# A change to a kernel

A Trainium2 kernel in raw Bass. Each change is traced through the code before it is run; then its result is given, and at the end why.

## The inputs

From the reference program:

~~~python
kernel_name = 'mk_xattn_ffn_d1_seqx_r8_f7d8eb'
~~~

The reference program's inputs, by name, type and shape:

~~~text
x: float32 [32, 56, 128]
ctx_1024: float32 [32, 1500, 128]
mask_BxSxS2_bf1: bool [32, 56, 1500]
L0_xattn_Wk: float32 [128, 128]
L0_xattn_bk: float32 [128]
L0_xattn_Wq: float32 [128, 128]
L0_xattn_bq: float32 [128]
L0_xattn_Wv: float32 [128, 128]
L0_xattn_bv: float32 [128]
L0_xattn_Wo: float32 [128, 128]
L0_xattn_bo: float32 [128]
L0_ffn_gate_w: float32 [128, 8]
L0_ffn_gate_b: float32 [8]
L0_ffn_w1: float32 [8, 128, 512]
L0_ffn_b1: float32 [8, 512]
L0_ffn_w2: float32 [8, 512, 128]
L0_ffn_b2: float32 [8, 128]
~~~

## The kernel

This version passes the check below. Parts that the changes do not touch are left out, as marked.

~~~python
from contextlib import ExitStack
import numpy as np
import concourse.bass as bass
from concourse import mybir
B, S, S2, D = 32, 56, 1500, 128
H, HD = 16, 8
E, FF, TOP_K = 8, 512, 2
CAP = int(1.25 * B * S / E)
SLOT_TILE = 96
SLOT_TILES = 3
SLOTS = SLOT_TILE * SLOT_TILES
PAD = 64
PAIRS = B // 2
GP = 2
GROUPS = PAIRS // GP
GT = GP * 2 * PAD
KEYS = S + 1
HP = H // 2
VW = 2 * (HD + 1)
FC = FF // 128
REC = D + 2
N_DST = TOP_K * B * S
FAR = 8192.0
GONE = -1.0e30
PRODUCTS = 6
STACK_WRITES = 7
KQ = 4
KCH = 25
N_KCH = S2 // KQ // KCH
def wait(eng, sem, value):
    if isinstance(value, int) and value <= 0:
        return
    eng.wait_ge(sem, value)
def hold(eng, passed):
    eng.sem_inc(passed, 1)
def build(nc, x, ctx, mask, wk, bk, wq, bq, wv, bv, wo, bo, gate_w, gate_b, w1, b1, w2, b2, out):
    f32, bf16, i32, u8 = mybir.dt.float32, mybir.dt.bfloat16, mybir.dt.int32, mybir.dt.uint8
    ALU, ACT, X = mybir.AluOpType, mybir.ActivationFunctionType, mybir.AxisListType.X
    add, sub, mult = ALU.add, ALU.subtract, ALU.mult
    with ExitStack() as stack:
        def sb(name, shape, dt=f32):
            return stack.enter_context(nc.sbuf_tensor(name, shape, dt))
        def sem(name):
            return stack.enter_context(nc.semaphore(name))
        def dram(name, shape, dt=f32):
            return nc.dram_tensor(name, shape, dt, kind="Internal").ap()
# ... lines 47 to 54 left out
        before = sb("before", [128, 128], bf16)
        valid = sb("valid", [128, 128], bf16)
# ... lines 57 to 70 left out
        xs = sb("xs", [128, PAIRS, D])
        x2 = sb("x2", [128, PAIRS, D])
# ... lines 73 to 85 left out
        stat1, mv1 = sb("stat1", [128, GP, 6]), sb("mv1", [128, GP, 2])
        ve1, rs1, nb1 = (sb(n, [128, GP]) for n in ("ve1", "rs1", "nb1"))
        xn = sb("xn", [128, GP, D])
        frontT = sb("frontT", [128, 2, GT])
        qk = sb("qk", [128, 2, GT])
        rest = sb("rest", [128, 2, GT])
        parts = sb("parts", [128, 2, 3, GT], bf16)
# ... lines 93 to 102 left out
        stat2, mv2 = sb("stat2", [128, GP, 6]), sb("mv2", [128, GP, 2])
        ve2, rs2, nb2 = (sb(n, [128, GP]) for n in ("ve2", "rs2", "nb2"))
        xn2 = sb("xn2", [128, GP, D])
        rec = sb("rec", [128, TOP_K, GP, REC])
        xn2T = sb("xn2T", [128, GT])
        logit = sb("logit", [128, GP, E])
        lmax = sb("lmax", [128, GP])
        prob = sb("prob", [128, GP, E])
# ... lines 111 to 116 left out
        taken = sb("taken", [128, GP, E], bf16)
        earlier = sb("earlier", [128, GP, E], bf16)
# ... lines 119 to 134 left out
        bank = [stack.enter_context(nc.psum_tensor(f"bank{i}", [128, 512], f32)) for i in range(8)]
        score_b = [[bank[0], bank[1]], [bank[2], bank[0]]]
        probT_b = bank[4:6]
        post_b, front_b, mix_b = bank[3], bank[6], bank[7]
        av_p = mix_b[:, 0:HP * VW]
        post_p = post_b[:, 0:GT]
        gate_p = post_b[:, GT:GT + GP * E]
        rank_p = mix_b[:, HP * VW:HP * VW + GP * E]
# ... lines 143 to 146 left out
        passed = {n: sem(f"passed_{n}") for n in ("dve", "pool")}
        cleared, const_step, const_done, bias_step, bias_done = (
            sem(n) for n in ("cleared", "const_step", "const_done", "bias_step", "bias_done"))
# ... lines 150 to 152 left out
        stat1_d, mv1_d, ve1_d, rs1_d, nb1_d, xn_d = (
            sem(n) for n in ("stat1_d", "mv1_d", "ve1_d", "rs1_d", "nb1_d", "xn_d"))
        frontT_d, frontT_ev, qk_d, qk_ev = (sem(n) for n in ("frontT_d", "frontT_ev", "qk_d", "qk_ev"))
        hi_d, rest_d, mid_d, lo_d = (sem(n) for n in ("hi_d", "rest_d", "mid_d", "lo_d"))
        vT_d, vT_ev, v_d, vals_d = (sem(n) for n in ("vT_d", "vT_ev", "v_d", "vals_d"))
        score_d, max_d, sub_d, exp_d = (sem(n) for n in ("score_d", "max_d", "sub_d", "exp_d"))
        probT_d, probT_ev, av_d, rden_d, y_d = (sem(n) for n in ("probT_d", "probT_ev", "av_d", "rden_d", "y_d"))
        yT_d, yT_ev, o_d, xbo_d, x2_d = (sem(n) for n in ("yT_d", "yT_ev", "o_d", "xbo_d", "x2_d"))
        stat2_d, mv2_d, ve2_d, rs2_d, nb2_d, xn2_d = (
            sem(n) for n in ("stat2_d", "mv2_d", "ve2_d", "rs2_d", "nb2_d", "xn2_d"))
        xn2T_d, xn2T_ev, gate_d, lsub_d, lexp_d = (sem(n) for n in ("xn2T_d", "xn2T_ev", "gate_d", "lsub_d", "lexp_d"))
        route, weight_d, taken_d, earlier_d, rank_d, place, rec_free, rec_d, recw_d, slot_d, disp_out = (
            sem(n) for n in ("route", "weight_d", "taken_d", "earlier_d", "rank_d", "place", "rec_free", "rec_d", "recw_d", "slot_d",
                             "disp_out"))
# ... lines 167 to 175 left out
        def pipeline(eng, it):
            first, last = 2, GROUPS - 3
            for g in range(-3, first):
                it(g, g)
            with eng.Fori(first, last) as g:
                it(g, first)
            for g in range(last, GROUPS + 2):
                it(g, g)
        def stages(s):
            return (s + 3 < GROUPS, 0 <= s + 2 < GROUPS, 0 <= s + 1 < GROUPS, 0 <= s < GROUPS,
                    0 <= s - 1 < GROUPS, 0 <= s - 2)
# ... lines 187 to 213 left out
            def load_context(tile, signal, t):
                sp.dma_start(tile[:], ctx_tiles[:, bass.ds(GP * t, GP), :]).then_inc(signal, 16)
# ... lines 216 to 222 left out
            def load_rest():
                sp.dma_start(b1_s[:], b1).then_inc(wb_in, 16)
                sp.dma_start(b2_s[:], b2.rearrange("e d -> (e d)").partition_broadcast(128)
                             .rearrange("p (e d) -> p e d", e=E)).then_inc(wb_in, 16)
                for i in range(2):
                    sp.dma_start(w1_s[i][:], w1v[i]).then_inc(we_in[i], 16)
                    sp.dma_start(w2_s[i][:], w2v[i]).then_inc(we_in[i], 16)
                sp.dma_start(slots_d.rearrange("(p a) r -> p (a r)", p=128),
                             zeros[:, 0:E * SLOTS * REC // 128]).then_inc(zero_out, 16)
                sp.dma_start(choice_d.rearrange("(p a) r -> p (a r)", p=128), zeros).then_inc(zero_out, 16)
# ... lines 233 to 260 left out
            def load_expert(e, i, first):
                if not first:
                    sp.wait_ge(xgT_d, e - 1)
                    sp.wait_ge(wgt_d, e - 1)
                    sp.wait_ge(dst_d, e - 1)
                sp.dma_start(xg[i][:], slots_v[e]).then_inc(xg_in[i], 16)
                if not first:
                    sp.wait_ge(down_d, SLOT_TILES * (e - 1))
                    sp.dma_start(w1_s[i][:], w1v[e]).then_inc(we_in[i], 16)
                    sp.dma_start(w2_s[i][:], w2v[e]).then_inc(we_in[i], 16)
# ... lines 271 to 294 left out
        def _(pool):
# ... lines 296 to 317 left out
            with pool.If(flag > 0):
# ... lines 319 to 333 left out
                for w in range(KQ):
                    gp.tensor_tensor(mean[:], mean[:], quarter[:, w, :], add).then_inc(slow_step, 1)
                    pool.wait_ge(slow_step, N_KCH * KCH + 2 + w)
                gp.tensor_scalar(mean[:], mean[:], 1.0 / S2, None, mult).then_inc(slow_step, 1)
                pool.wait_ge(slow_step, N_KCH * KCH + 2 + KQ)
            pool.sem_inc(rec_free, 1)
            pool.dma_start(ctx_batches[:, S, :], mean[:]).then_inc(mean_out, 16)
            def it(g, s):
                norm, front, values, attn, router, dispatch = stages(s)
                if router:
                    pool.wait_ge(ve2_d, g)
                    gp.tensor_tensor(rs2[:], ve2[:], minus_half[:], ALU.pow).then_inc(rs2_d, 1)
                if front:
                    pool.wait_ge(hi_d, g + 3)
                    gp.tensor_tensor(rest[:], qk[:], parts[:, :, 0, :], sub).then_inc(rest_d, 1)
                if norm:
                    pool.wait_ge(ve1_d, g + 4)
                    gp.tensor_tensor(rs1[:], ve1[:], minus_half[:], ALU.pow).then_inc(rs1_d, 1)
                if front:
                    pool.wait_ge(mid_d, g + 3)
                    pool.wait_ge(rest_d, g + 3)
                    gp.tensor_tensor(parts[:, :, 2, :], rest[:], parts[:, :, 1, :], sub).then_inc(lo_d, 1)
                if dispatch:
                    pool.wait_ge(rec_d, 2 * (g - 1))
                    pool.wait_ge(recw_d, g - 1)
                    pool.wait_ge(slot_d, g - 1)
# ... lines 360 to 362 left out
                    for p in range(GP):
                        for k in range(TOP_K):
                            gp.indirect_dma_start(
                                out=slots_d, out_offset=bass.IndirectOffsetOnAxis(ap=slot_i[:, k, p:p + 1], axis=0),
                                in_=rec[:, k, p, :], in_offset=None, bounds_check=E * SLOTS - 1,
                                oob_is_err=False).then_inc(disp_out, 16)
                if front:
                    if s == -2:
                        pool.wait_ge(x_in, 32)
                        pool.wait_ge(bo_in, 16)
                    t = g + 2
                    gp.tensor_tensor(x2[:, bass.ds(GP * t, GP), :], xs[:, bass.ds(GP * t, GP), :],
                                     bo_s[:].unsqueeze(1).broadcast_to([128, GP, D]), add).then_inc(xbo_d, 1)
                if dispatch:
                    pool.wait_ge(disp_out, 64 * (g - 1))
                    pool.sem_inc(rec_free, 1)
            pipeline(pool, it)
            def send(e, i):
                if isinstance(e, int) and e == 0:
                    pool.wait_ge(zero_out, 16)
                pool.wait_ge(ow_d, e + 1)
                hold(pool, passed["pool"])
                for t in range(SLOT_TILES):
                    gp.indirect_dma_start(
                        out=choice_d, out_offset=bass.IndirectOffsetOnAxis(ap=dst_i[i][:, t:t + 1], axis=0),
                        in_=ow[i][:, t, :], in_offset=None, bounds_check=N_DST - 1,
                        oob_is_err=False).then_inc(comb_out[i], 16)
# ... lines 390 to 395 left out
        def _(act):
            sc = nc.scalar
            def it(g, s):
                norm, front, values, attn, router, dispatch = stages(s)
                def exponentials(p, i):
                    act.wait_ge(sub_d, 4 * g + 2 * p + i + 1)
                    heads = probs[p][:, 8 * i:8 * i + 8, 0:KEYS]
                    sc.activation(heads, heads, ACT.Exp).then_inc(exp_d, 1)
                def evacuate(p):
                    for i in range(2):
                        act.wait_ge(probT_d, 4 * g + 2 * p + i + 1)
                        sc.activation(probsT[p][:, 4 * i:4 * i + 4, :].rearrange("a h q -> a (h q)"), probT_b[i][:],
                                      ACT.Copy).then_inc(probT_ev, 1)
                def normalise(to, tiles, t, scale, shift, done):
                    for p in range(GP):
                        sc.activation(to[:, p, :], tiles[:, GP * t + p, :], ACT.Identity, bias=shift[:, p:p + 1],
                                      scale=scale[:, p:p + 1]).then_inc(done, 1)
                if router:
                    act.wait_ge(yT_d, g)
                    sc.activation(yT[:], post_p, ACT.Copy).then_inc(yT_ev, 1)
                if front:
                    act.wait_ge(frontT_d, g + 3)
                    sc.activation(frontT[:].rearrange("p a t -> p (a t)"), front_b[:], ACT.Copy).then_inc(frontT_ev, 1)
                if attn:
                    exponentials(0, 0)
                    exponentials(0, 1)
                if dispatch:
                    act.wait_ge(rec_free, g - 1)
                    act.wait_ge(xn2_d, GP * (g - 1))
                    sc.activation(rec[:, :, :, 0:D], xn2[:].unsqueeze(1).broadcast_to([128, TOP_K, GP, D]), ACT.Copy)\
                        .then_inc(rec_d, 1)
                    sc.activation(rec[:, :, :, D + 1], dest[:, :, bass.ds(GP * (g - 2), GP)], ACT.Copy)\
                        .then_inc(rec_d, 1)
                if attn:
                    evacuate(0)
                if front:
                    if s == -2:
                        act.wait_ge(bqs_done, 1)
                        act.wait_ge(w_in, 64)
                    act.wait_ge(qk_d, g + 3)
                    wait(act, lo_d, g + 2)
                    sc.activation(qk[:, 0, :], front_b[:, 0:GT], ACT.Identity, bias=bqs[:],
                                  scale=float(1.0 / np.sqrt(np.float32(HD)))).then_inc(qk_ev, 1)
                    sc.activation(qk[:, 1, :], front_b[:, GT:2 * GT], ACT.Identity, bias=bk_s[:])\
                        .then_inc(qk_ev, 1)
                    act.wait_ge(qk_ev, 2 * (g + 3))
                    wait(act, parts_out, 16 * STACK_WRITES * (g + 2))
                    sc.activation(parts[:, :, 0, :], qk[:], ACT.Copy).then_inc(hi_d, 1)
                if router:
                    act.wait_ge(nb2_d, g)
                    wait(act, xn2T_d, g - 1)
                    if dispatch:
                        act.wait_ge(rec_d, 2 * (g - 1) - 1)
                    normalise(xn2, x2, g - 1, rs2, nb2, xn2_d)
                if attn:
                    exponentials(1, 0)
                    exponentials(1, 1)
                if values:
                    act.wait_ge(vT_d, g + 2)
                    for n in range(2):
                        sc.activation(ctxvT[:, :, n, :], front_b[:, 0:GT].rearrange("p (b k) -> p b k", k=PAD),
                                      ACT.Copy).then_inc(vT_ev, 1)
                if router:
                    act.wait_ge(xn2T_d, g)
                    sc.activation(xn2T[:], post_p, ACT.Copy).then_inc(xn2T_ev, 1)
                if front:
                    act.wait_ge(rest_d, g + 3)
                    sc.activation(parts[:, :, 1, :], rest[:], ACT.Copy).then_inc(mid_d, 1)
                if attn:
                    evacuate(1)
                if router:
                    act.wait_ge(lsub_d, g)
                    sc.activation(prob[:], logit[:], ACT.Exp).then_inc(lexp_d, 1)
                if norm:
                    act.wait_ge(nb1_d, g + 4)
                    wait(act, frontT_d, g + 3)
                    normalise(xn, xs, g + 3, rs1, nb1, xn_d)
            pipeline(act, it)
            act.wait_ge(wb_in, 32)
            def expert(e, i):
                act.wait_ge(xgT_d, e + 1)
                sc.activation(xgT[i][:], probT_b[i][:, 0:SLOTS], ACT.Copy).then_inc(xgT_ev, 1)
                for f in (0, 2):
                    act.wait_ge(up_d, FC * e + f + 1)
                    sc.activation(hid[i][:, f, :], bank[f][:, 0:SLOTS], ACT.Relu, bias=b1_s[:, e, f:f + 1])\
                        .then_inc(hid_a, 1)
# ... lines 482 to 485 left out
        def _(dve):
# ... lines 487 to 524 left out
            def stats(t, tiles, stat, stat_d):
                for p in range(GP):
                    ve.bn_stats(stat[:, p, :], tiles[:, GP * t + p, :]).then_inc(stat_d, 1)
            def mean_variance(t, stat, mv, stat_d, mv_d):
                wait(dve, stat_d, GP * (t + 1))
                hold(dve, passed["dve"])
                for p in range(GP):
                    ve.bn_aggr(mv[:, p, :], stat[:, p, :]).then_inc(mv_d, 1)
            def add_eps(t, mv, vee, mv_d, ve_d):
                wait(dve, mv_d, GP * (t + 1))
                ve.tensor_scalar(vee[:], mv[:, :, 1], 1e-5, None, add).then_inc(ve_d, 1)
            def shift(t, mv, rs, nb, rs_d, nb_d):
                wait(dve, rs_d, t + 1)
                ve.scalar_tensor_tensor(nb[:], mv[:, :, 0], -1.0, rs[:], mult, mult).then_inc(nb_d, 1)
            def clear_buffers():
                dve.wait_ge(w_in, 64)
                ve.tensor_scalar(bqs[:], bq_s[:], float(1.0 / np.sqrt(np.float32(HD))), None, mult)\
                    .then_inc(bqs_done, 1)
                ve.memset(chosen[:], 0.0).then_inc(all_clear, 1)
                for p in range(GP):
                    ve.memset(probs[p][:], 0.0)
                ve.memset(earlier[:], 0.0).then_inc(cleared, 1)
                ve.memset(vals[:], 0.0).then_inc(cleared, 1)
                dve.wait_ge(cleared, 5)
                ve.memset(vals[0:PAD, :, :, HD], 1.0)
                ve.memset(vals[PAD:128, :, :, VW - 1], 1.0).then_inc(cleared, 1)
            def it(g, s):
                norm, front, values, attn, router, dispatch = stages(s)
                def maxima(p, i):
                    dve.wait_ge(score_d, 4 * g + 2 * p + i + 1)
                    ve.reduce_max(row_max[:, p, 8 * i:8 * i + 8],
                                  score_b[p][i][:].rearrange("q (h k) -> q h k", k=PAD)[:, :, 0:KEYS], X)\
                        .then_inc(max_d, 1)
                def less_maxima(p, i):
                    if i == 0:
                        wait(dve, probT_d, 4 * (g - 1) + 2 * p + 2)
                    dve.wait_ge(max_d, 4 * g + 2 * p + i + 1)
                    ve.tensor_tensor(probs[p][:, 8 * i:8 * i + 8, 0:KEYS],
                                     score_b[p][i][:].rearrange("q (h k) -> q h k", k=PAD)[:, :, 0:KEYS],
                                     row_max[:, p, 8 * i:8 * i + 8].unsqueeze(2).broadcast_to([128, 8, KEYS]), sub)\
                        .then_inc(sub_d, 1)
                def divide(p, t):
                    dve.wait_ge(av_d, 2 * t + p + 1)
                    heads = av_p.rearrange("q (h d) -> q h d", d=HD + 1)
                    ve.reciprocal(rden[:, p, :], heads[:, :, HD]).then_inc(rden_d, 1)
                    dve.wait_ge(rden_d, 2 * t + p + 1)
                    ve.tensor_tensor(y[:, p, :].rearrange("q (h d) -> q h d", d=HD), heads[:, :, 0:HD],
                                     rden[:, p, :].unsqueeze(2).broadcast_to([128, H, HD]), mult).then_inc(y_d, 1)
                def values_in(j):
                    if s == 0 and j == 0:
                        dve.wait_ge(wl_in, 80)
                    dve.wait_ge(v_d, g + 1)
                    wait(dve, av_d, 2 * g)
                    half = slice(PAD * j, PAD * (j + 1))
                    ve.tensor_tensor(
                        vals[half, :, :, (HD + 1) * j:(HD + 1) * j + HD],
                        front_b[half, :].rearrange("k (b h two d) -> k b h two d", b=2 * GP, two=2, d=HD)[:, :, :, j, :],
                        bv_s[half, :].rearrange("k (h two d) -> k h two d", two=2, d=HD)[:, :, j, :]
                        .unsqueeze(1).broadcast_to([PAD, 2 * GP, HP, HD]), add).then_inc(vals_d, 1)
                def per_tile(ap):
                    return ap.unsqueeze(2).broadcast_to([128, GP, E])
                def ranks():
                    t = g - 2
                    dve.wait_ge(rank_d, t + 1)
                    rank = rank_p.rearrange("q (p e) -> q p e", e=E)
                    ve.tensor_scalar(over[:], rank, CAP + 0.5, FAR, ALU.is_gt, mult).then_inc(place, 1)
                    ve.tensor_tensor(slot_e[:], rank, slot_base[:].unsqueeze(1).broadcast_to([128, GP, E]), add)\
                        .then_inc(place, 1)
                    ve.tensor_tensor(earlier[:, 0, :], earlier[:, 1, :], taken[:, 1, :], add).then_inc(earlier_d, 1)
                def slots_of_experts():
                    dve.wait_ge(place, 4 * (g - 2) + 2)
                    ve.tensor_tensor(slot_e[:], slot_e[:], over[:], add).then_inc(place, 1)
                def slots_of_choices():
                    dve.wait_ge(place, 4 * (g - 2) + 3)
                    ve.tensor_tensor(slot_k[:], onehot[:], slot_e[:].unsqueeze(1)
                                     .broadcast_to([128, TOP_K, GP, E]), mult).then_inc(place, 1)
                def slots():
                    dve.wait_ge(place, 4 * (g - 1))
                    dve.wait_ge(rec_free, g - 1)
                    dve.wait_ge(weight_d, g - 1)
                    ve.tensor_copy(rec[:, :, :, D], weight[:]).then_inc(recw_d, 1)
                    with nc.allow_low_precision(reason="slots are whole numbers, summed in float32"):
                        ve.reduce_sum(slot_i[:], slot_k[:], X).then_inc(slot_d, 1)
                def residual():
                    dve.wait_ge(o_d, g)
                    dve.wait_ge(xbo_d, g)
                    tiles = x2[:, bass.ds(GP * (g - 1), GP), :].rearrange("q p d -> q (p d)")
                    ve.tensor_tensor(tiles, tiles, post_p, add).then_inc(x2_d, 1)
                if router:
                    divide(1, g - 1)
                if s == -2:
                    clear_buffers()
                if attn:
                    values_in(0)
                    values_in(1)
                    maxima(0, 0)
                    less_maxima(0, 0)
                    maxima(0, 1)
                    less_maxima(0, 1)
                if router:
                    residual()
                if attn:
                    maxima(1, 0)
                if router:
                    dve.wait_ge(x2_d, g)
                    hold(dve, passed["dve"])
                    stats(g - 1, x2, stat2, stat2_d)
                if dispatch:
                    ranks()
                if router:
                    mean_variance(g - 1, stat2, mv2, stat2_d, mv2_d)
                if dispatch:
                    slots_of_experts()
                if router:
                    add_eps(g - 1, mv2, ve2, mv2_d, ve2_d)
                if attn:
                    less_maxima(1, 0)
                if dispatch:
                    slots_of_choices()
# ... lines 644 to 649 left out
                if attn:
                    less_maxima(1, 1)
                if norm:
                    stats(g + 3, xs, stat1, stat1_d)
                    mean_variance(g + 3, stat1, mv1, stat1_d, mv1_d)
                if attn:
                    divide(0, g)
                if norm:
                    add_eps(g + 3, mv1, ve1, mv1_d, ve1_d)
                    if not attn:
                        shift(g + 3, mv1, rs1, nb1, rs1_d, nb1_d)
                if router:
                    t = g - 1
                    steps = [0]
                    def step(ins):
                        steps[0] += 1
                        ins.then_inc(route, 1)
                    def after():
                        dve.wait_ge(route, ROUTE * t + steps[0])
                    dve.wait_ge(gate_d, g)
                    step(ve.tensor_tensor(logit[:], gate_p.rearrange("q (p e) -> q p e", e=E),
                                          gb_s[:].unsqueeze(1).broadcast_to([128, GP, E]), add))
                    after()
                    step(ve.reduce_max(lmax[:], logit[:], X))
                    after()
                    ve.tensor_tensor(logit[:], logit[:], per_tile(lmax[:]), sub).then_inc(lsub_d, 1)
                if norm and attn:
                    shift(g + 3, mv1, rs1, nb1, rs1_d, nb1_d)
                if router:
                    dve.wait_ge(lexp_d, g)
                    step(ve.reduce_sum(esum[:], prob[:], X))
                    after()
                    step(ve.reciprocal(esum[:], esum[:]))
                    after()
                    step(ve.tensor_tensor(prob[:], prob[:], per_tile(esum[:]), mult))
                    after()
                    hold(dve, passed["dve"])
                    for p in range(GP):
                        step(ve.max(top[:, p, :], prob[:, p, :]))
                    after()
                    hold(dve, passed["dve"])
                    for p in range(GP):
                        step(ve.max_index(top_i[:, p, :], top[:, p, :], prob[:, p, :]))
                    step(ve.tensor_tensor(topsum[:], top[:, :, 0], top[:, :, 1], add))
                    after()
                    step(ve.tensor_tensor(onehot[:], expert_no[:].unsqueeze(1).unsqueeze(1)
                                          .broadcast_to([128, TOP_K, GP, E]),
                                          top_i[:, :, 0:TOP_K].rearrange("q p k -> q k p").unsqueeze(3)
                                          .broadcast_to([128, TOP_K, GP, E]), ALU.is_equal))
                    step(ve.reciprocal(topsum[:], topsum[:]))
                    after()
                    ve.tensor_tensor(taken[:], onehot[:, 0], onehot[:, 1], add).then_inc(taken_d, 1)
                    ve.tensor_tensor(weight[:], top[:, :, 0:TOP_K].rearrange("q p k -> q k p"),
                                     topsum[:].unsqueeze(1).broadcast_to([128, TOP_K, GP]), mult).then_inc(weight_d, 1)
                    dve.wait_ge(taken_d, g)
                    wait(dve, earlier_d, 2 * t)
                    ve.tensor_tensor(earlier[:, 1, :], earlier[:, 0, :], taken[:, 0, :], add).then_inc(earlier_d, 1)
                    assert steps[0] == ROUTE, steps
            ROUTE = 12
            pipeline(dve, it)
            def weights_and_places(e, i, first=False):
                dve.wait_ge(xg_in[i], 8 * (e - i) + 16)
                if not first:
                    dve.wait_ge(comb_out[i], 8 * SLOT_TILES * (e - i))
                ve.tensor_copy(weight_s[i][:], xg[i][:, :, D]).then_inc(wgt_d, 1)
                ve.tensor_scalar(far_s[i][:], xg[i][:, :, D + 1], 0.5, FAR, ALU.is_lt, mult).then_inc(far_d, 1)
                dve.wait_ge(far_d, e + 1)
                ve.scalar_tensor_tensor(dst_i[i][:], xg[i][:, :, D + 1], -1.0, far_s[i][:], add, add).then_inc(dst_d, 1)
            def expert(e, i, more=True, first=False):
                for f in (1, 3):
                    dve.wait_ge(up_d, FC * e + f + 1)
# ... lines 721 to 750 left out
        def _(pe):
# ... lines 752 to 755 left out
            def it(g, s):
                norm, front, values, attn, router, dispatch = stages(s)
                def scores(p, i):
                    wait(pe, sub_d, 4 * g + ((0, -2), (-1, 1))[p][i])
                    rows = bias[:, GP * g + p, :].unsqueeze(1).broadcast_to([128, 8, PAD])
                    mm(score_b[p][i][:], ident_b[:], rows, start=True, stop=False, skip_group_check=True)
                    for h in range(8):
                        for j in range(2):
                            cols = slice(128 * p + PAD * j, 128 * p + PAD * (j + 1))
                            last = mm(score_b[p][i][PAD * j:PAD * (j + 1), PAD * h:PAD * (h + 1)],
                                      q6[:, 8 * i + h, cols], k6[:, 8 * i + h, cols], start=False, stop=True,
                                      skip_group_check=True)
                    last.then_inc(score_d, 1)
                def transpose_probs(p):
                    for i in range(2):
                        pe.wait_ge(exp_d, 4 * g + 2 * p + i + 1)
                        wait(pe, probT_ev, 4 * g + 2 * p + i - 1)
                        for h in range(4):
                            hp = 4 * i + h
                            last = tr(probT_b[i][:, 128 * h:128 * (h + 1)],
                                      probs[p][:, 2 * hp:2 * hp + 2, :].rearrange("q h k -> q (h k)"), ident[:])
                        last.then_inc(probT_d, 1)
                def mix_values(p):
                    pe.wait_ge(probT_ev, 4 * g + 2 * p + 2)
                    pe.wait_ge(vals_d, 2 * (g + 1))
                    wait(pe, y_d, 2 * g + p)
                    if dispatch:
                        pe.wait_ge(place, 4 * (g - 2) + 2)
                    for j in range(2):
                        for hp in range(HP):
                            last = mm(av_p[PAD * j:PAD * (j + 1), VW * hp:VW * (hp + 1)],
                                      probsT[p][:, hp, PAD * j:PAD * (j + 1)], vals[:, GP * p + j, hp, :],
                                      start=True, stop=True, skip_group_check=True)
                    last.then_inc(av_d, 1)
                if s == -2:
                    pe.wait_ge(w_in, 64)
                def transpose_to_post(tile):
                    for p in range(GP):
                        last = tr(post_p[:, 128 * p:128 * (p + 1)], tile[:, p, :], ident[:])
                    return last
                if attn:
                    if s == 0:
                        pe.wait_ge(bias_done, 1)
                        pe.wait_ge(cleared, 6)
                    pe.wait_ge(stacks_in, 32 * (g + 1))
                    scores(0, 0)
                if router:
                    pe.wait_ge(y_d, 2 * g)
                    transpose_to_post(y).then_inc(yT_d, 1)
                if attn:
                    scores(0, 1)
                if dispatch:
                    pe.wait_ge(earlier_d, 2 * (g - 2) + 1)
                    pe.wait_ge(y_d, 2 * g if attn else 2 * GROUPS)
                    mm(rank_p, before[:], taken[:].rearrange("q p e -> q (p e)"), start=True, stop=False)
                    mm(rank_p, valid[:], earlier[:].rearrange("q p e -> q (p e)"), start=False, stop=True)\
                        .then_inc(rank_d, 1)
                if front:
                    pe.wait_ge(xn_d, GP * (g + 3))
                    pe.wait_ge(ctxk_in, 16 * (g + 3))
                    wait(pe, vals_d, 2 * (g + 1))
                    for p in range(GP):
                        tr(front_b[:, 128 * p:128 * (p + 1)], xn[:, p, :], ident[:])
                        last = tr(front_b[:, GT + 128 * p:GT + 128 * (p + 1)], ctxk[:, p, :], ident[:])
                    last.then_inc(frontT_d, 1)
                if attn:
                    scores(1, 0)
# ... lines 823 to 829 left out
                    last.then_inc(o_d, 1)
                if attn:
                    scores(1, 1)
                if attn:
                    transpose_probs(0)
                if front:
                    pe.wait_ge(frontT_ev, g + 3)
                    mm(front_b[:, 0:GT], wq_s[:], frontT[:, 0, :], start=True, stop=True)
                    mm(front_b[:, GT:2 * GT], wk_s[:], frontT[:, 1, :], start=True, stop=True).then_inc(qk_d, 1)
                if attn:
                    mix_values(0)
                if router:
                    pe.wait_ge(xn2_d, GP * g)
                    transpose_to_post(xn2).then_inc(xn2T_d, 1)
                if attn:
                    transpose_probs(1)
                if values:
                    if front:
                        pe.wait_ge(qk_ev, 2 * (g + 3))
                    else:
                        wait(pe, vals_d, 2 * (g + 1))
                    pe.wait_ge(ctxv_in, 16 * (g + 2))
                    for p in range(GP):
                        last = tr(front_b[:, 128 * p:128 * (p + 1)], ctxv[:, p, :], ident[:])
                    last.then_inc(vT_d, 1)
                if router:
                    pe.wait_ge(xn2T_ev, g)
                    for p in range(GP):
                        last = mm(gate_p[:, E * p:E * (p + 1)], xn2T[:, 128 * p:128 * (p + 1)], gw_s[:],
                                  start=True, stop=True)
                    last.then_inc(gate_d, 1)
                if values:
                    if s == -1:
                        pe.wait_ge(wl_in, 80)
                    pe.wait_ge(vT_ev, 2 * (g + 2))
                    for b in range(2 * GP):
                        last = mm(front_b[:, D * b:D * (b + 1)], ctxvT[:, b, :, :].rearrange("c n k -> c (n k)"),
                                  wv_s[:], start=True, stop=True)
                    last.then_inc(v_d, 1)
                if attn:
                    mix_values(1)
            pipeline(pe, it)
            def transpose_slots(e, i):
                pe.wait_ge(xg_in[i], 8 * (e - i) + 16)
                wait(pe, xgT_ev, e - 1)
                for t in range(SLOT_TILES):
                    last = tr(probT_b[i][:, SLOT_TILE * t:SLOT_TILE * (t + 1)], xg[i][:, t, 0:D],
                              ident[0:SLOT_TILE, 0:SLOT_TILE])
                last.then_inc(xgT_d, 1)
            def expert(e, i, more):
                pe.wait_ge(we_in[i], 16 * (e - i) + 32)
                pe.wait_ge(xgT_ev, e + 1)
                wait(pe, hid_a, 2 * e)
                wait(pe, hid_v, 2 * e)
                for f in range(FC):
# ... lines 885 to 905 left out
def kernel(x, ctx_1024, mask_BxSxS2_bf1, L0_xattn_Wk, L0_xattn_bk, L0_xattn_Wq, L0_xattn_bq, L0_xattn_Wv,
# ... lines 907 to 910 left out
    def by_feature(a):
        a = np.asarray(a)
        return np.ascontiguousarray(a.reshape(*a.shape[:-1], H, HD).swapaxes(-1, -2).reshape(a.shape))
# ... lines 914 to 925 left out
    ins, feed = [], {}
    for name, a in arrays.items():
        a = np.ascontiguousarray(a)
        feed[f"{name}_in"] = a
        ins.append(nc.dram_tensor(f"{name}_in", a.shape, mybir.dt.from_np(a.dtype), kind="ExternalInput").ap())
    out = nc.dram_tensor("out", (B, S, D), mybir.dt.float32, kind="ExternalOutput").ap()
# ... lines 932 to 934 left out
~~~

## The check

Each version is built for the chip and then run in the instruction-level simulator with its race detector on. The run must end, and the outputs must be finite and agree with the reference within bounds. A version can fail by a data race, a semaphore race, a deadlock, NaN or inf, wrong values, a read of memory that it has not written, or a refusal by the build. The simulator fills memory that was never written with NaN and refuses most reads of bytes that still belong to an earlier tile. The race detector takes semaphore waits and drains, with what follows from them, as order. Queue order serves between TensorE's matmuls and transposes, except in the row-tile case below; on another engine it does not order a compute instruction's write after an earlier compute instruction's read, whatever the distance. It also counts as data races, when nothing orders them, two engines on one PSUM bank and 32-partition quadrant, reads included; two matmuls from different row tiles of one tiling mode into one bank and quadrant; and two Pool instructions in which different Q7 cores both read or both write the same 16 partitions, the cores being counted from each operand's start partition. A wait on an engine's compute instruction covers its earlier compute instructions. Most reads of SBUF or PSUM bytes last written under another tensor's name are refused, padding included.

## Change 1, to the kernel above

~~~diff
--- before.py
+++ after.py
@@ -343,16 +343,10 @@
                 if router:
                     pool.wait_ge(ve2_d, g)
                     gp.tensor_tensor(rs2[:], ve2[:], minus_half[:], ALU.pow).then_inc(rs2_d, 1)
-                if front:
-                    pool.wait_ge(hi_d, g + 3)
-                    gp.tensor_tensor(rest[:], qk[:], parts[:, :, 0, :], sub).then_inc(rest_d, 1)
                 if norm:
                     pool.wait_ge(ve1_d, g + 4)
+                    wait(pool, xn_d, GP * (g + 3))
                     gp.tensor_tensor(rs1[:], ve1[:], minus_half[:], ALU.pow).then_inc(rs1_d, 1)
-                if front:
-                    pool.wait_ge(mid_d, g + 3)
-                    pool.wait_ge(rest_d, g + 3)
-                    gp.tensor_tensor(parts[:, :, 2, :], rest[:], parts[:, :, 1, :], sub).then_inc(lo_d, 1)
                 if dispatch:
                     pool.wait_ge(rec_d, 2 * (g - 1))
                     pool.wait_ge(recw_d, g - 1)
@@ -366,6 +360,13 @@
                                 out=slots_d, out_offset=bass.IndirectOffsetOnAxis(ap=slot_i[:, k, p:p + 1], axis=0),
                                 in_=rec[:, k, p, :], in_offset=None, bounds_check=E * SLOTS - 1,
                                 oob_is_err=False).then_inc(disp_out, 16)
+                if front:
+                    pool.wait_ge(hi_d, g + 3)
+                    gp.tensor_tensor(rest[:], qk[:], parts[:, :, 0, :], sub).then_inc(rest_d, 1)
+                if front:
+                    pool.wait_ge(mid_d, g + 3)
+                    pool.wait_ge(rest_d, g + 3)
+                    gp.tensor_tensor(parts[:, :, 2, :], rest[:], parts[:, :, 1, :], sub).then_inc(lo_d, 1)
                 if front:
                     if s == -2:
                         pool.wait_ge(x_in, 32)
@@ -413,12 +414,6 @@
                 if router:
                     act.wait_ge(yT_d, g)
                     sc.activation(yT[:], post_p, ACT.Copy).then_inc(yT_ev, 1)
-                if front:
-                    act.wait_ge(frontT_d, g + 3)
-                    sc.activation(frontT[:].rearrange("p a t -> p (a t)"), front_b[:], ACT.Copy).then_inc(frontT_ev, 1)
-                if attn:
-                    exponentials(0, 0)
-                    exponentials(0, 1)
                 if dispatch:
                     act.wait_ge(rec_free, g - 1)
                     act.wait_ge(xn2_d, GP * (g - 1))
@@ -426,8 +421,23 @@
                         .then_inc(rec_d, 1)
                     sc.activation(rec[:, :, :, D + 1], dest[:, :, bass.ds(GP * (g - 2), GP)], ACT.Copy)\
                         .then_inc(rec_d, 1)
+                if front:
+                    act.wait_ge(frontT_d, g + 3)
+                    sc.activation(frontT[:].rearrange("p a t -> p (a t)"), front_b[:], ACT.Copy).then_inc(frontT_ev, 1)
+                if attn:
+                    exponentials(0, 0)
+                    exponentials(0, 1)
                 if attn:
                     evacuate(0)
+                if attn:
+                    exponentials(1, 0)
+                    exponentials(1, 1)
+                if router:
+                    act.wait_ge(nb2_d, g)
+                    wait(act, xn2T_d, g - 1)
+                    if dispatch:
+                        act.wait_ge(rec_d, 2 * (g - 1) - 1)
+                    normalise(xn2, x2, g - 1, rs2, nb2, xn2_d)
                 if front:
                     if s == -2:
                         act.wait_ge(bqs_done, 1)
@@ -442,30 +452,21 @@
                     wait(act, parts_out, 16 * STACK_WRITES * (g + 2))
                     sc.activation(parts[:, :, 0, :], qk[:], ACT.Copy).then_inc(hi_d, 1)
                 if router:
-                    act.wait_ge(nb2_d, g)
-                    wait(act, xn2T_d, g - 1)
-                    if dispatch:
-                        act.wait_ge(rec_d, 2 * (g - 1) - 1)
-                    normalise(xn2, x2, g - 1, rs2, nb2, xn2_d)
-                if attn:
-                    exponentials(1, 0)
-                    exponentials(1, 1)
+                    act.wait_ge(xn2T_d, g)
+                    sc.activation(xn2T[:], post_p, ACT.Copy).then_inc(xn2T_ev, 1)
+                if attn:
+                    evacuate(1)
                 if values:
                     act.wait_ge(vT_d, g + 2)
                     for n in range(2):
                         sc.activation(ctxvT[:, :, n, :], front_b[:, 0:GT].rearrange("p (b k) -> p b k", k=PAD),
                                       ACT.Copy).then_inc(vT_ev, 1)
                 if router:
-                    act.wait_ge(xn2T_d, g)
-                    sc.activation(xn2T[:], post_p, ACT.Copy).then_inc(xn2T_ev, 1)
+                    act.wait_ge(lsub_d, g)
+                    sc.activation(prob[:], logit[:], ACT.Exp).then_inc(lexp_d, 1)
                 if front:
                     act.wait_ge(rest_d, g + 3)
                     sc.activation(parts[:, :, 1, :], rest[:], ACT.Copy).then_inc(mid_d, 1)
-                if attn:
-                    evacuate(1)
-                if router:
-                    act.wait_ge(lsub_d, g)
-                    sc.activation(prob[:], logit[:], ACT.Exp).then_inc(lexp_d, 1)
                 if norm:
                     act.wait_ge(nb1_d, g + 4)
                     wait(act, frontT_d, g + 3)
@@ -571,10 +572,11 @@
                     ve.tensor_tensor(y[:, p, :].rearrange("q (h d) -> q h d", d=HD), heads[:, :, 0:HD],
                                      rden[:, p, :].unsqueeze(2).broadcast_to([128, H, HD]), mult).then_inc(y_d, 1)
                 def values_in(j):
-                    if s == 0 and j == 0:
+                    if s == -1 and j == 0:
                         dve.wait_ge(wl_in, 80)
-                    dve.wait_ge(v_d, g + 1)
-                    wait(dve, av_d, 2 * g)
+                        dve.wait_ge(cleared, 6)
+                    dve.wait_ge(v_d, g + 2)
+                    wait(dve, av_d, 2 * (g + 1))
                     half = slice(PAD * j, PAD * (j + 1))
                     ve.tensor_tensor(
                         vals[half, :, :, (HD + 1) * j:(HD + 1) * j + HD],
@@ -610,101 +612,115 @@
                     dve.wait_ge(xbo_d, g)
                     tiles = x2[:, bass.ds(GP * (g - 1), GP), :].rearrange("q p d -> q (p d)")
                     ve.tensor_tensor(tiles, tiles, post_p, add).then_inc(x2_d, 1)
-                if router:
-                    divide(1, g - 1)
-                if s == -2:
-                    clear_buffers()
-                if attn:
-                    values_in(0)
-                    values_in(1)
-                    maxima(0, 0)
-                    less_maxima(0, 0)
-                    maxima(0, 1)
-                    less_maxima(0, 1)
-                if router:
-                    residual()
-                if attn:
-                    maxima(1, 0)
-                if router:
-                    dve.wait_ge(x2_d, g)
-                    hold(dve, passed["dve"])
-                    stats(g - 1, x2, stat2, stat2_d)
-                if dispatch:
-                    ranks()
-                if router:
-                    mean_variance(g - 1, stat2, mv2, stat2_d, mv2_d)
-                if dispatch:
-                    slots_of_experts()
-                if router:
-                    add_eps(g - 1, mv2, ve2, mv2_d, ve2_d)
-                if attn:
-                    less_maxima(1, 0)
-                if dispatch:
-                    slots_of_choices()
-                if attn:
-                    maxima(1, 1)
-                if dispatch:
-                    slots()
-                if router:
-                    shift(g - 1, mv2, rs2, nb2, rs2_d, nb2_d)
-                if attn:
-                    less_maxima(1, 1)
-                if norm:
-                    stats(g + 3, xs, stat1, stat1_d)
-                    mean_variance(g + 3, stat1, mv1, stat1_d, mv1_d)
-                if attn:
-                    divide(0, g)
-                if norm:
-                    add_eps(g + 3, mv1, ve1, mv1_d, ve1_d)
-                    if not attn:
-                        shift(g + 3, mv1, rs1, nb1, rs1_d, nb1_d)
-                if router:
-                    t = g - 1
-                    steps = [0]
-                    def step(ins):
-                        steps[0] += 1
-                        ins.then_inc(route, 1)
-                    def after():
-                        dve.wait_ge(route, ROUTE * t + steps[0])
-                    dve.wait_ge(gate_d, g)
+                def step(ins):
+                    ins.then_inc(route, 1)
+                def after(t, steps):
+                    dve.wait_ge(route, ROUTE * t + steps)
+                def logits(t):
+                    dve.wait_ge(gate_d, t + 1)
                     step(ve.tensor_tensor(logit[:], gate_p.rearrange("q (p e) -> q p e", e=E),
                                           gb_s[:].unsqueeze(1).broadcast_to([128, GP, E]), add))
-                    after()
+                    after(t, 1)
                     step(ve.reduce_max(lmax[:], logit[:], X))
-                    after()
+                    after(t, 2)
                     ve.tensor_tensor(logit[:], logit[:], per_tile(lmax[:]), sub).then_inc(lsub_d, 1)
-                if norm and attn:
-                    shift(g + 3, mv1, rs1, nb1, rs1_d, nb1_d)
-                if router:
-                    dve.wait_ge(lexp_d, g)
+                def experts_probs(t):
+                    dve.wait_ge(lexp_d, t + 1)
                     step(ve.reduce_sum(esum[:], prob[:], X))
-                    after()
+                    after(t, 3)
                     step(ve.reciprocal(esum[:], esum[:]))
-                    after()
+                    after(t, 4)
                     step(ve.tensor_tensor(prob[:], prob[:], per_tile(esum[:]), mult))
-                    after()
+                    after(t, 5)
                     hold(dve, passed["dve"])
                     for p in range(GP):
                         step(ve.max(top[:, p, :], prob[:, p, :]))
-                    after()
+                def two_greatest(t):
+                    after(t, 5 + GP)
                     hold(dve, passed["dve"])
                     for p in range(GP):
                         step(ve.max_index(top_i[:, p, :], top[:, p, :], prob[:, p, :]))
                     step(ve.tensor_tensor(topsum[:], top[:, :, 0], top[:, :, 1], add))
-                    after()
+                def choices(t):
+                    after(t, 6 + 2 * GP)
                     step(ve.tensor_tensor(onehot[:], expert_no[:].unsqueeze(1).unsqueeze(1)
                                           .broadcast_to([128, TOP_K, GP, E]),
                                           top_i[:, :, 0:TOP_K].rearrange("q p k -> q k p").unsqueeze(3)
                                           .broadcast_to([128, TOP_K, GP, E]), ALU.is_equal))
                     step(ve.reciprocal(topsum[:], topsum[:]))
-                    after()
+                def weights(t):
+                    after(t, 8 + 2 * GP)
                     ve.tensor_tensor(taken[:], onehot[:, 0], onehot[:, 1], add).then_inc(taken_d, 1)
                     ve.tensor_tensor(weight[:], top[:, :, 0:TOP_K].rearrange("q p k -> q k p"),
                                      topsum[:].unsqueeze(1).broadcast_to([128, TOP_K, GP]), mult).then_inc(weight_d, 1)
-                    dve.wait_ge(taken_d, g)
+                def add_earlier(t):
+                    dve.wait_ge(taken_d, t + 1)
                     wait(dve, earlier_d, 2 * t)
                     ve.tensor_tensor(earlier[:, 1, :], earlier[:, 0, :], taken[:, 0, :], add).then_inc(earlier_d, 1)
-                    assert steps[0] == ROUTE, steps
+                if s == -2:
+                    clear_buffers()
+                if attn:
+                    maxima(0, 0)
+                if dispatch:
+                    two_greatest(g - 2)
+                if attn:
+                    less_maxima(0, 0)
+                if dispatch:
+                    choices(g - 2)
+                if attn:
+                    maxima(0, 1)
+                if dispatch:
+                    weights(g - 2)
+                if attn:
+                    less_maxima(0, 1)
+                if dispatch:
+                    add_earlier(g - 2)
+                if router:
+                    residual()
+                if attn:
+                    maxima(1, 0)
+                if router:
+                    dve.wait_ge(x2_d, g)
+                    hold(dve, passed["dve"])
+                    stats(g - 1, x2, stat2, stat2_d)
+                if norm:
+                    stats(g + 3, xs, stat1, stat1_d)
+                if dispatch:
+                    ranks()
+                if router:
+                    mean_variance(g - 1, stat2, mv2, stat2_d, mv2_d)
+                if norm:
+                    mean_variance(g + 3, stat1, mv1, stat1_d, mv1_d)
+                if dispatch:
+                    slots_of_experts()
+                if router:
+                    add_eps(g - 1, mv2, ve2, mv2_d, ve2_d)
+                if norm:
+                    add_eps(g + 3, mv1, ve1, mv1_d, ve1_d)
+                if attn:
+                    less_maxima(1, 0)
+                if dispatch:
+                    slots_of_choices()
+                if attn:
+                    maxima(1, 1)
+                if dispatch:
+                    slots()
+                if router:
+                    shift(g - 1, mv2, rs2, nb2, rs2_d, nb2_d)
+                if attn:
+                    less_maxima(1, 1)
+                if norm:
+                    shift(g + 3, mv1, rs1, nb1, rs1_d, nb1_d)
+                if attn:
+                    divide(0, g)
+                if router:
+                    logits(g - 1)
+                    experts_probs(g - 1)
+                if attn:
+                    divide(1, g)
+                if values:
+                    values_in(0)
+                    values_in(1)
             ROUTE = 12
             pipeline(dve, it)
             def weights_and_places(e, i, first=False):
@@ -804,12 +820,6 @@
                     transpose_to_post(y).then_inc(yT_d, 1)
                 if attn:
                     scores(0, 1)
-                if dispatch:
-                    pe.wait_ge(earlier_d, 2 * (g - 2) + 1)
-                    pe.wait_ge(y_d, 2 * g if attn else 2 * GROUPS)
-                    mm(rank_p, before[:], taken[:].rearrange("q p e -> q (p e)"), start=True, stop=False)
-                    mm(rank_p, valid[:], earlier[:].rearrange("q p e -> q (p e)"), start=False, stop=True)\
-                        .then_inc(rank_d, 1)
                 if front:
                     pe.wait_ge(xn_d, GP * (g + 3))
                     pe.wait_ge(ctxk_in, 16 * (g + 3))
@@ -830,6 +840,12 @@
                     last.then_inc(o_d, 1)
                 if attn:
                     scores(1, 1)
+                if dispatch:
+                    pe.wait_ge(earlier_d, 2 * (g - 2) + 1)
+                    pe.wait_ge(y_d, 2 * g if attn else 2 * GROUPS)
+                    mm(rank_p, before[:], taken[:].rearrange("q p e -> q (p e)"), start=True, stop=False)
+                    mm(rank_p, valid[:], earlier[:].rearrange("q p e -> q (p e)"), start=False, stop=True)\
+                        .then_inc(rank_d, 1)
                 if attn:
                     transpose_probs(0)
                 if front:
@@ -858,6 +874,8 @@
                         last = mm(gate_p[:, E * p:E * (p + 1)], xn2T[:, 128 * p:128 * (p + 1)], gw_s[:],
                                   start=True, stop=True)
                     last.then_inc(gate_d, 1)
+                if attn:
+                    mix_values(1)
                 if values:
                     if s == -1:
                         pe.wait_ge(wl_in, 80)
@@ -866,8 +884,6 @@
                         last = mm(front_b[:, D * b:D * (b + 1)], ctxvT[:, b, :, :].rearrange("c n k -> c (n k)"),
                                   wv_s[:], start=True, stop=True)
                     last.then_inc(v_d, 1)
-                if attn:
-                    mix_values(1)
             pipeline(pe, it)
             def transpose_slots(e, i):
                 pe.wait_ge(xg_in[i], 8 * (e - i) + 16)
~~~

### Trace

1. Hunks, in the diff's order.
- Pool: `rest` and `lo` move below the dispatch DMAs; `rs1` gains `wait(pool, xn_d, GP * (g + 3))`.
- ACT: the `rec` copies go before `frontT` and `exponentials(0, *)`; `exponentials(1, *)` and `normalise(xn2...)` go before the `qk` block; then `xn2T`, `evacuate(1)`, `ctxvT`, `prob`, `mid`, `xn`.
- DVE `values_in`: now works on tile g+1 (`v_d, g + 2`, `av_d, 2 * (g + 1)`, `cleared, 6` at s == -1).
- DVE body: routing is split over two iterations (`logits`, `experts_probs` for g-1; `two_greatest` to `add_earlier` for g-2); `divide(1, g)` moves to the end of its own iteration; norm work moves.
- PE: the rank matmuls go after `scores(1, 1)`; `mix_values(1)` goes before the value matmuls.

2. Trips. GROUPS = 8. Python runs -3..1, `Fori` 2..4, Python 5..9. Norm is s ≤ 4, front -2..5, values -1..6, attn 0..7, router 1..8, dispatch 2..9.

3. Does `rs1` survive until its readers finish? At g=0, t=3, the new wait asks `xn_d` ≥ 6, which is tiles 0..2 normalised by ACT. DVE's own read in `shift` of tile 2 precedes `add_eps` of tile 3, whose `ve1_d` Pool awaits. At g=-3 the value is 0 and is skipped. `nb1` follows: `shift` waits `rs1_d`, which Pool raised after that `xn_d` wait. Closed.

4. Pool's `rest` is written at g after `lo` read it at g-1, and queue order does not order that. `hi_d, g + 3` does: ACT executed `wait(act, lo_d, g + 2)` before producing `hi`. The same wait guards `qk`.
`rs2`: Pool awaits `ve2_d` g; DVE reached it after `gate_d` of the previous tile, hence after `xn2T_ev` and `xn2_d`, so ACT's reads are finished.

5. Route counts. For tile t: `logits` 2, `experts_probs` 3+2, `two_greatest` 2+1, `choices` 2, together 12 = ROUTE. Waits are 12t+1, +2, +3, +4, +5, +7, +10, +12. At g=2, tile 0 resumes at 7 with `after(0, 7)`, ends at 12, then `logits(1)` waits 13. At g=9, `two_greatest(7)` runs alone and ends at 96. In `Fori` at g=2 the register wait `earlier_d` ≥ 0 is harmless.

6. Can routing state be overwritten across the split? `prob` is rewritten by ACT after `lsub_d` g, which DVE raises after `two_greatest(g-2)`, so the read is covered. `logit` is rewritten only after DVE waited `lexp_d` of the preceding tile. `top` and `esum` are rewritten behind route waits later than `weights(g-2)`. `onehot` of g-2 is awaited through 12t+12 before `slots_of_choices`; its next writer comes after route waits that cover that reader.
`weight`: `slots` asks `weight_d` g-1, exactly what `weights(g-2)` gives.

7. `taken` and `earlier`. PE waits `earlier_d` 2(g-2)+1, so at g=2 it needs 1, raised by `add_earlier(0)`, with `taken` written before it. `ranks` then raises 2. At g=3 `weights(1)` rewrites `taken`: PE's read was awaited by `rank_d` 1, and DVE's own read in `ranks` at g=2 lies before the route increments awaited at `after(1, 7)`. `add_earlier(1)` asks 2. Consistent up to t=7.

8. Bank 7 holds `av_p` and `rank_p`. The rank matmul waits `y_d` 2g, and `divide(1, g-1)` raises that after its PSUM reads; for g=8, 9 it is 16. `mix_values(0)` waits `place` 4(g-2)+2, after both rank reads; `mix_values(1)` waits `y_d` 2g+1, after `divide(0, g)`. The rank matmul at g=9 follows `earlier_d` 15, which lies after `ranks` of g=8.

9. Bank 3 holds `post_p` and `gate_p`. Could the y transpose of the next iteration meet DVE's logits read? PE waits `y_d` 2g, raised by `divide(1, g-1)`, now after `logits(g-2)` in DVE's program; a wait on an engine's compute instruction covers its earlier compute instructions. At g=8 the value 16 comes from iteration 7, after `logits(6)`. The gate matmul waits `xn2T_ev`; the xn2 transpose follows `xn2_d`, hence `nb2_d` and the residual's read. The wait for `yT_ev` before the o matmul is among left-out lines and unchanged.

10. Bank 6. DVE reads at `v_d` g+2; PE's next front transposes wait `vals_d` 2(g+1), i.e. tile g, read in iteration g-1. At g=0 it is 2, raised at g=-1. At g=6 the else branch waits 14, tiles 0..6. Within an iteration `frontT_ev`, `qk_ev` and `vT_ev` separate PE from ACT.

11. `vals` is single-buffered: does tile g+1 overwrite it while `mix_values(1)` reads? `wait(dve, av_d, 2 * (g + 1))` asks for both mixes of g. At g=-1 it is skipped, and `cleared, 6` orders both memsets of ones. `wl_in` 80 precedes the first read of `bv_s`, as PE also waits at s=-1. `mix_values` at g needs 2(g+1), reached in g-1. `y` is rewritten by `divide(0, g)` after `av_d` 2g+1, later on PE than the y transpose.

12. Scores: `sub_d` order is still 00, 01, 10, 11, so bank 0's 4g and 4g+1 hold. `exp_d`, `probT_d` and `probT_ev` also keep their order. `probsT` is rewritten after transposes that follow the earlier mixes on PE.
`rec`: ACT waits `rec_free` g-1. `xn2` is rewritten only after `rec_d` 2(g-1)-1 and `xn2T_d` g-1.

13. Deadlock, middle trip g=3. PE: scores, y, front (xn from g=2), o, `scores(1,1)` needing the first subtraction. DVE: through `add_earlier(1)` needs only scores; residual needs o; `ranks` needs PE's rank, which needs `add_earlier`. ACT: yT, rec (Pool's g=2 end), frontT, exponentials 0, evacuate 0, exponentials 1; the last needs DVE past `slots` and `shift`, met by Pool's `rs2`. Pool then gets `slot_d`, independent of Pool's own front blocks of this trip. ACT qk follows, PE `vT` needs `qk_ev`, then gate, `mix_values(1)` with `divide(0)` done before `logits`, then v.
ACT's `prob` needs `logits`, which needs gate; `mid` needs `rest`, which needs `hi` and the dispatch DMAs' waits, all upstream. `xn` needs `shift`, with `rs1` issued before Pool's dispatch block. No cycle.
Ends: at s=-3 Pool's `rs1` needs only `ve1_d`; at s=9 dispatch runs alone.

14. SP's loop is left out. In both versions `lo` follows `ctxvT`, and so all four scores of the tile, so ordering it later after evacuate 1 and `logits` adds no printed dependency on SP.

15. `stat1`/`mv1`: `mean_variance` waits this iteration's `stat1_d`, later than the previous `shift`, so `mv1` is safe; `stat1` was covered by the earlier `mv1_d` wait. Operands and engines are unchanged, and no new tensor appears.

16. Forecast: no fault was found. The riskiest new access is `values_in` writing tile g+1 into single-buffered `vals`, closed by `wait(dve, av_d, 2 * (g + 1))`; the split routing closes on `ROUTE * t + steps`. The version is expected to pass, with the remaining doubt in unseen SP lines.

Verdict before the run: it passes the check (chance of passing: 87 in 100).

### Result

The version passed the check.

## Why change 1 passed

A near version failed with a data race:

~~~text
RaceCondition: Single-core race (core 0)
WRITE(rs1) without proper synchronization with prior op READ(rs1) which is Activation instruction #1, but this WRITE is only synchronized with Activation instructions through #0.
Prior Instruction I-680 : ACT Activation wait:S[nb1_d]>=1 out=[dt.float32@xn_set:[[256, 128], [1, 128]]] in=[dt.float32@xs_set:[[2048, 128], [1, 128]], dt.float32@nb1_set:[[2, 128], [1, 1]], dt.float32@rs1_set:[[2, 128], [1, 1]], 0] func=ActivationFunctionType.Identity  update:S[xn_d]++1
[cut]
~~~

From that version to this one:

~~~diff
--- before.py
+++ after.py
@@ -346,4 +346,5 @@
                 if norm:
                     pool.wait_ge(ve1_d, g + 4)
+                    wait(pool, xn_d, GP * (g + 3))
                     gp.tensor_tensor(rs1[:], ve1[:], minus_half[:], ALU.pow).then_inc(rs1_d, 1)
                 if dispatch:
~~~

`rs1` is one buffer: Pool rewrites it for tile g+3 while ACT's `normalise(xn, xs, g + 3, rs1, nb1, xn_d)` of the preceding iteration may still read it as `scale`. `pool.wait_ge(ve1_d, g + 4)` orders DVE's work and does not by itself wait for that ACT read.

Before the change, Pool waited `hi_d, g + 3` for `rest` ahead of the `rs1` write. ACT raises that count after the previous iteration's `xn` instructions, and a wait on an engine's compute instruction covers its earlier compute instructions. The change moves that wait below the write, so its protection goes too. `wait(pool, xn_d, GP * (g + 3))` replaces it: 2 at g=-2, 6 at g=0, all tiles before the one being written.

The near version lacks only this line. Its message names `WRITE(rs1)` against ACT instruction I-680, which reads `rs1_set` after `nb1_d` ≥ 1 and raises `xn_d`: tile 0. The writer is not named; likely it is Pool's `pow` for tile 1 at g=-2, where the added wait would ask `xn_d` ≥ 2.

The rule, that only semaphore waits and drains, with what follows from them, order one engine's write after another engine's read, comes from the check's statement; the message reports this write as synchronized with ACT only through instruction #0. Behaviour on the chip: not run.

The trace in hindsight. The forecast was right. Step 3 decided it: it asks whether `rs1` survives its readers and closes on the new `xn_d` wait, 6 at g=0. It does not say that the moved `hi_d` wait had done this work before. No step that the forecast rests on is false; step 5 is loose in one place, since `two_greatest(7)` itself brings `route` to 94 and `choices(7)` then brings it to 96. Step 16 ranks `vals` as the riskiest access, whereas the near version shows a failure at `rs1`; the `av_d` wait on `vals` was not tested by removal. Steps 9 and 14 rested partly on left-out lines (the o matmul's wait, SP's loop); the pass settles both for the simulator.

To carry over. When a block is moved on one engine's queue, list the waits that move with it and check whether an instruction now ahead of them relied on one of them to protect a single buffer from another engine's earlier read.
